# A change to a kernel

A Trainium2 kernel in raw Bass. Each change is traced through the code before it is run; then its result is given, and at the end why.

## The inputs

From the reference program:

~~~python
kernel_name = 'mk_sandwich_d2_jaxref_r8_255d4e'
~~~

The reference program's inputs, by name, type and shape:

~~~text
L0_attn_hidden_states: float32 [2, 1024, 256]
L0_attn_slope_rate: float32 [16, 1, 1]
L0_attn_w_qkv: float32 [6144, 256]
L0_attn_w_gate: float32 [2048, 256]
L0_attn_w_out: float32 [256, 2048]
L0_attn_norm_w: float32 [2048]
L0_ffn_gate_w: float32 [16, 256]
L0_ffn_w_gate_up: float32 [16, 256, 352]
L0_ffn_w_down: float32 [16, 176, 256]
L0_ffn_shared_gate_up: float32 [256, 704]
L0_ffn_shared_down: float32 [352, 256]
L1_attn_Wq: float32 [256, 256]
L1_attn_bq: float32 [256]
L1_attn_Wk: float32 [256, 32]
L1_attn_bk: float32 [32]
L1_attn_Wv: float32 [256, 32]
L1_attn_bv: float32 [32]
L1_attn_Wo: float32 [256, 256]
L1_attn_bo: float32 [256]
L1_ffn_w_gate_up: float32 [2048, 256]
L1_ffn_w_down: float32 [256, 1024]
~~~

## The kernel

This version passes the check below. Parts that the changes do not touch are left out, as marked.

~~~python
import numpy as np
import concourse.bass as bass
from concourse import mybir
from concourse.alu_op_type import AluOpType as ALU
from contextlib import ExitStack
F32 = mybir.dt.float32
F32R = mybir.dt.float32r
BF16 = mybir.dt.bfloat16
I32 = mybir.dt.int32
ACT = mybir.ActivationFunctionType
AX = mybir.AxisListType
P = 128
BATCH, SEQ, HID = 2, 1024, 256
# ... lines 14 to 16 left out
SEG = 512
SEGS = TOK // SEG
TPS = SEG // P
NH, HD = 16, 128
BLK = 32
RMS_EPS, LN_EPS = 1e-6, 1e-5
PAIRS = NH // 2
DMA = 16
def three_passes(nc, out, lhs, rhs, first=True, last=True, skip=False):
    (lh, ll), (rh, rl) = lhs, rhs
    nc.tensor.matmul(out, lh, rh, start=first, stop=False, skip_group_check=skip)
    nc.tensor.matmul(out, lh, rl, start=False, stop=False, skip_group_check=skip)
    return nc.tensor.matmul(out, ll, rh, start=False, stop=last, skip_group_check=skip)
# ... lines 30 to 48 left out
    def banks(self, n, first=0):
# ... lines 50 to 53 left out
class Chain:
    def __init__(self, eng, sem, base=0):
        self.eng, self.sem, self.base, self.n = eng, sem, base, 0
    def step(self, ins):
        self.n += 1
        ins.then_inc(self.sem, 1)
    def link(self, ins):
        self.step(ins)
        self.wait()
    def wait(self):
        self.eng.wait_ge(self.sem, self.base + self.n)
# ... lines 65 to 67 left out
        self.slopes, self.neg, self.cols = c.sb("slopes", [P, NH]), c.sb("neg", [P, NH]), c.sb("cols", [P, 1])
# ... lines 69 to 104 left out
class Norms:
    ROUNDS = SEGS + 2
    def __init__(self, c, keep, tag, y, banks, z_all=None, pool_from=SEGS + 1):
        self.pool_from, self.added, self.z_y_ready = pool_from, c.sem(f"{tag}_added"), c.sem(f"{tag}_z_y")
        self.keep, self.y, self.banks, self.z_all = keep, y, banks, z_all
        sb = lambda n, shape, dt=F32: c.sb(f"{tag}_{n}", shape, dt)
        self.stats, self.mean_var = sb("stats", [P, 2 * TPS, 6]), sb("mean_var", [P, 2 * TPS, 2])
        self.spread, self.root, self.scale, self.shift = (sb(n, [P, 2 * TPS]) for n in ("spread", "root", "scale", "shift"))
        self.z_y = sb("z_y", [P, TPS, HID]) if y is not None else None
        self.z_one = sb("z_x", [P, TPS, HID]) if z_all is None else None
        self.spread_ready, self.root_ready, self.affine_ready, self.z_x_ready, self.turned, self.high, self.low = (
            c.sem(f"{tag}_{n}") for n in ("spread", "root", "affine", "z_x", "turned", "high", "low"))
        self.first = 0 if y is not None else 1
# ... lines 118 to 123 left out
    def dve_round(self, dve, chain, r, y_wait=None, split=True):
        n = r - self.first
        if r <= SEGS:
            if self.y is not None and 1 <= r < self.pool_from:
                xs = self.tiles(self.keep.x, r - 1)
# ... lines 129 to 140 left out
            chain.wait()
            for col, _ in columns:
                chain.step(dve.bn_aggr(self.mean_var[:, col, :], self.stats[:, col, :]))
            chain.wait()
            at = self.span(r)
            dve.tensor_scalar(self.spread[:, at], self.mean_var[:, at, 1], LN_EPS, None, ALU.add).then_inc(self.spread_ready, 1)
        if r >= 2 and split:
            self.dve_low(dve, r - 2)
        if r <= SEGS:
            dve.wait_ge(self.root_ready, n + 1)
            chain.link(dve.reciprocal(self.scale[:, at], self.root[:, at]))
            dve.scalar_tensor_tensor(self.shift[:, at], self.mean_var[:, at, 0], -1.0, self.scale[:, at], ALU.mult, ALU.mult).then_inc(self.affine_ready, 1)
            if self.y is not None and r < SEGS:
# ... lines 154 to 160 left out
                chain.wait()
    def dve_low(self, dve, g):
        for k in range(KT):
            dve.wait_ge(self.high, KT * g + k + 1)
            at = slice(g * SEG, (g + 1) * SEG)
            dve.tensor_tensor(self.keep.xT_lo[:, k, at], self.banks[k][:], self.keep.xT_hi[:, k, at].bitcast(F32),
                              ALU.subtract).then_inc(self.low, 1)
    def pool_add(self, pool, r):
        pool.wait_ge(self.z_y_ready, (r - self.pool_from + 1) * TPS)
        xs = self.tiles(self.keep.x, r - 1)
        pool.tensor_tensor(xs, xs, self.z_y[:], ALU.add).then_inc(self.added, 1)
    def act_root(self, act, r, split=True):
        if r <= SEGS:
            act.wait_ge(self.spread_ready, r - self.first + 1)
            at = self.span(r)
            act.activation(self.root[:, at], self.spread[:, at], ACT.Sqrt).then_inc(self.root_ready, 1)
        if r >= 2 and split:
            self.act_high(act, r - 2)
    def act_high(self, act, g):
        for k in range(KT):
            act.wait_ge(self.turned, KT * g + k + 1)
            act.activation(self.keep.xT_hi[:, k, g * SEG:(g + 1) * SEG], self.banks[k][:], ACT.Copy).then_inc(self.high, 1)
    def act_apply(self, act, r):
        if not 1 <= r <= SEGS:
            return
        act.wait_ge(self.affine_ready, r - self.first + 1)
        for j in range(TPS):
            last = act.activation(self.z_x(r - 1)[:, j, :], self.keep.x[:, (r - 1) * TPS + j, :], ACT.Identity,
                                  scale=self.scale[:, TPS + j:TPS + j + 1], bias=self.shift[:, TPS + j:TPS + j + 1])
# ... lines 190 to 198 left out
class AttentionOutput:
# ... lines 200 to 203 left out
        self.ones_ready, self.sums, self.spread_ready, self.root_ready, self.factor_ready, self.back, self.y_ready = (
            c.sem(n) for n in ("ones", "sums", "spread", "root", "factor", "back", "y_ready"))
    def columns(self, g):
        return slice(g * TPS, (g + 1) * TPS)
    def pe_sums(self, pe, g, banks):
        pe.wait_ge(self.ones_ready, 1)
        for j in range(TPS):
            toks = slice((g * TPS + j) * P, (g * TPS + j + 1) * P)
            last = pe.matmul(banks[0][:, 2 * j:2 * j + 2], self.keep.squares[:, toks], self.ones[:], start=True, stop=True)
        last.then_inc(self.sums, 1)
    def dve_factor(self, dve, g, banks):
        at = self.columns(g)
        dve.wait_ge(self.sums, g + 1)
        dve.tensor_scalar(self.spread[:, at], banks[0][:, 0:2 * TPS].rearrange("p (t a) -> p t a", a=2)[:, :, 0],
                          1.0 / (NH * HD), RMS_EPS, ALU.mult, ALU.add).then_inc(self.spread_ready, 1)
        dve.wait_ge(self.root_ready, g + 1)
        dve.reciprocal(self.factor[:, at], self.root[:, at]).then_inc(self.factor_ready, 1)
    def act_root(self, act, g):
        at = self.columns(g)
        act.wait_ge(self.spread_ready, g + 1)
        act.activation(self.root[:, at], self.spread[:, at], ACT.Sqrt).then_inc(self.root_ready, 1)
    def pe_turn(self, pe, g, banks):
        pe.wait_ge(self.spread_ready, g + 1)
        for half in range(2):
            for i in range(2):
                for f in range(KT):
                    at = slice((2 * half + i) * P, (2 * half + i + 1) * P)
                    last = pe.transpose(banks[half][:, i * HID + f * P:i * HID + (f + 1) * P], self.keep.acc[:, g, f, at], self.keep.ident[:])
            last.then_inc(self.back, 1)
    def act_take(self, act, g, banks):
        act.wait_ge(self.factor_ready, g + 1)
        for half in range(2):
            act.wait_ge(self.back, 2 * g + half + 1)
# ... lines 237 to 240 left out
def linear_attention(nc, keep, x, slope, w_pairs, wout_pairs, norm_w, output, after):
    with Scope(nc, "lin") as c:
        raw = c.sb("raw", [P, KT, 1024])
        w_hi, w_lo = c.sb("w_hi", [P, KT, 1024], F32R), c.sb("w_lo", [P, KT, 1024], F32R)
# ... lines 245 to 254 left out
        bank = c.banks(8)
        sem = c.sem
        raw_in, raw_out_in, norm_sem = sem("raw_in"), sem("raw_out_in"), sem("norm_in")
        w_hi_done, w_lo_done, wo_done, wo_hi_done = sem("w_hi"), sem("w_lo"), sem("wo"), sem("wo_hi")
# ... lines 259 to 272 left out
        COL = {("q", 0): 0, ("k", 0): 1, ("q", 1): 2, ("k", 1): 3, ("g", 0): 4, ("g", 1): 5}
        def pe_pass(pe, hp, first, last_pass=False):
            def project(job, a, to, seg):
                cols = slice(COL[job, a] * P, (COL[job, a] + 1) * P)
                toks = slice(seg * SEG, (seg + 1) * SEG)
# ... lines 278 to 283 left out
            for seg in range(SEGS):
# ... lines 285 to 302 left out
                for b in range(2):
                    if not (first and seg <= 1):
                        pe.wait_ge(acc_sb, 2 * t - 3 + b)
                    for j in range(2):
                        toks = slice(seg * SEG + (2 * b + j) * P, seg * SEG + (2 * b + j + 1) * P)
# ... lines 308 to 323 left out
                for a in range(2):
                    pe.wait_ge(q_sb, 2 * t + 2)
                    pe.wait_ge(k_sb, 2 * t + 2)
                    for j in range(TPS):
                        cols = slice(j * P, (j + 1) * P)
# ... lines 329 to 348 left out
                for a in range(2):
# ... lines 350 to 352 left out
                    for j in range(TPS):
                        cols = slice(j * P, (j + 1) * P)
# ... lines 355 to 372 left out
        def act_split(act, hp):
            act.wait_ge(raw_in, DMA * (hp + 1))
            for f in range(KT):
                act.activation(w_hi[:, f, :], raw[:, f, :], ACT.Copy).then_inc(w_hi_done, 1)
        def act_pass(act, hp, first, last):
            for seg in range(SEGS):
                t = 4 * hp + seg
                start = first and seg == 0
                for a in range(2):
# ... lines 382 to 384 left out
                    act.activation(q[:, a, :], bank[2 * a][:], ACT.Silu).then_inc(q_sb, 1)
                    act.wait_ge(k_mm, 2 * t + 1 + a)
                    act.activation(k[:, a, :], bank[2 * a + 1][:], ACT.Silu).then_inc(k_sb, 1)
                for b in range(2):
                    act.wait_ge(v_mm, 2 * t + 1 + b)
                    act.activation(v[:, 2 * b:2 * b + 2, :, :].rearrange("p c a e -> p (c a e)"), bank[4 + b][:], ACT.Silu).then_inc(v_sb, 1)
                for a in range(2):
# ... lines 392 to 394 left out
                    act.activation(th[:, a, :], bank[6 + a][:], ACT.Tanh, scale=0.5).then_inc(th_sb, 1)
# ... lines 396 to 399 left out
                for a in range(2):
                    act.wait_ge(t_mm, 2 * t + 1 + a)
                    act.activation(kd[:, a, :], bank[a][:], ACT.Copy, scale=k_dec[:, a:a + 1]).then_inc(kd_sb, 1)
# ... lines 403 to 406 left out
                for a in range(2):
                    act.wait_ge(o_mm, 2 * t + 1 + a)
                    act.activation(o[:, a, :], bank[a][:], ACT.Copy).then_inc(o_sb, 1)
# ... lines 410 to 422 left out
        def gate(dve, chain, t):
            for a in range(2):
# ... lines 425 to 429 left out
                dve.tensor_tensor(g_lo[:, a, :], g[:, a, :], g_hi[:, a, :].bitcast(F32), ALU.subtract).then_inc(g_sb, 1)
        def dve_split(dve, hp):
            for f in range(KT):
                dve.wait_ge(w_hi_done, 2 * hp + 1 + f)
                dve.tensor_tensor(w_lo[:, f, :], raw[:, f, :], w_hi[:, f, :].bitcast(F32), ALU.subtract).then_inc(w_lo_done, 1)
        def accumulate(dve, t, seg):
            for f in range(KT):
                dve.wait_ge(w_mm, 2 * t + 1 + f)
                part = keep.acc[:, seg, f, :]
                dve.tensor_tensor(part, part, bank[4 + f][:], ALU.add).then_inc(acc_sb, 1)
        def dve_pass(dve, hp, first, last, chain, norms_chain=None):
            for seg in range(SEGS):
# ... lines 442 to 445 left out
                if seg == 0:
                    two = bass.ds(2 * hp, 2)
                    dve.wait_ge(decays.masked, 2 if first else NH)
# ... lines 449 to 452 left out
                    dve.tensor_scalar(half_norm[:], norm_in[:, two], 0.5, None, ALU.mult).then_inc(heads_sb, 1)
                    dve.wait_ge(heads_sb, hp + 1)
                for a in range(2):
                    dve.wait_ge(q_sb, 2 * t + 1 + a)
                    dve.tensor_tensor(C4(qd[:, a, :]), C4(q[:, a, :]), q_dec[:, a:a + 1, :].broadcast_to([P, TPS, P]),
                                      ALU.mult).then_inc(qd_sb, 1)
                for a in range(2):
                    dve.wait_ge(s_mm, 2 * t + 1 + a)
                    dve.tensor_tensor(C4(st[:, a, :]), C4(bank[2 + a][:]), mask[:, a:a + 1, :].broadcast_to([P, TPS, P]),
                                      ALU.mult).then_inc(st_sb, 1)
# ... lines 463 to 466 left out
                if seg == 0:
# ... lines 468 to 470 left out
                    dve.tensor_tensor(wo_lo[:], raw_out[:], wo_hi[:].bitcast(F32), ALU.subtract).then_inc(wo_done, 1)
                for a in range(2):
                    dve.wait_ge(d_mm, 2 * t + 1 + a)
                    for j in range(n_states(seg)):
# ... lines 475 to 478 left out
                        else:
                            dve.wait_ge(state_sb, states(t, seg, a, j) if j else states(t - 1, seg - 1, a, n_states(seg - 1)))
                            dve.scalar_tensor_tensor(new, state[:, a, j, :], c_dec[:, a:a + 1], grown, ALU.mult, ALU.add).then_inc(state_sb, 1)
                if last and seg:
# ... lines 483 to 485 left out
                    after.dve_round(dve, norms_chain, seg - 1, lambda half: dve.wait_ge(output.y_ready, 2 * seg - 1 + half), split=False)
                if first and seg + 1 < SEGS:
                    norms.dve_low(dve, seg + 1)
                if first and seg + 3 <= SEGS:
# ... lines 490 to 493 left out
        def pool_pass(pool, hp, first):
            for seg in range(SEGS):
                part = keep.squares[:, seg * SEG:(seg + 1) * SEG]
                for a in range(2):
# ... lines 498 to 501 left out
                    pool.tensor_tensor(part, part, sq[:, a, :], ALU.add).then_inc(squares_sb, 1)
                if first and seg == 2:
                    decays.pool_heads(pool, 2, NH)
        STEPS_FIRST, STEPS = 1 + 4 + 6 * (SEGS - 1), 4 + 6 * SEGS
        with nc.Block() as block:
            @block.sync
            def _(sp):
                decays.load(sp, slope)
                tiles = x.rearrange("b (t p) f -> p (b t) f", p=P)
                for g in range(SEGS):
                    at = slice(g * TPS, (g + 1) * TPS)
                    sp.dma_start(keep.x[:, at, :], tiles[:, at, :]).then_inc(x_in[g], DMA)
# ... lines 514 to 553 left out
            def _(act):
                norms.act_root(act, 1)
# ... lines 556 to 558 left out
                norms.act_root(act, 2, split=False)
# ... lines 560 to 574 left out
def allocate(nc, keep, c):
    keep.x = c.sb("x", [P, TT, HID])
# ... lines 577 to 579 left out
def lay_out_linear(w_qkv, w_gate, w_out, norm_w):
# ... lines 581 to 585 left out
    wo = w_out.reshape(HID, PAIRS, 2, HD).transpose(1, 3, 2, 0)
    return {"wp": np.ascontiguousarray(w), "wop": np.ascontiguousarray(wo), "nw": np.ascontiguousarray(norm_w.reshape(NH, HD).T)}
class Affine:
    def __init__(self, c, tag, used):
        sb = lambda n, shape, dt=F32: c.sb(f"{tag}_{n}", shape, dt)
        self.stats, self.mean_var = sb("stats", [P, TPS, 6]), sb("mean_var", [P, TPS, 2])
        self.var, self.scale, self.shift, self.t = (sb(n, [P, TPS]) for n in ("var", "scale", "shift", "t"))
        self.stats_ready, self.ready, self.spread_ready, self.root_ready = (c.sem(f"{tag}_{n}") for n in ("stats", "affine", "spread", "root"))
        self.used, self.power, self.powered = used, sb("power", [P, TPS]), c.sem(f"{tag}_powered")
    def statistics(self, dve, chain, tiles, g, half):
        js = (2 * half, 2 * half + 1)
        for j in js:
            chain.step(dve.bn_stats(self.stats[:, j, :], tiles[:, j, :]))
        chain.wait()
        for j in js:
            if g and j == 0:
                dve.wait_ge(self.ready, g)
            dve.bn_aggr(self.mean_var[:, j, :], self.stats[:, j, :]).then_inc(self.stats_ready, 1)
    def dve_quick_scale(self, dve, chain, g):
        dve.wait_ge(self.stats_ready, TPS * (g + 1))
        dve.tensor_scalar(self.var[:], self.mean_var[:, :, 1], LN_EPS, None, ALU.add).then_inc(self.spread_ready, 1)
        dve.wait_ge(self.root_ready, 1)
        chain.link(dve.reciprocal(self.scale[:], self.t[:]))
        dve.scalar_tensor_tensor(self.shift[:], self.mean_var[:, :, 0], -1.0, self.scale[:], ALU.mult, ALU.mult).then_inc(self.ready, 1)
    def act_root(self, act):
        act.wait_ge(self.spread_ready, 1)
        act.activation(self.t[:], self.var[:], ACT.Sqrt).then_inc(self.root_ready, 1)
    def scale_and_shift(self, eng, chain, g):
        eng.wait_ge(self.stats_ready, TPS * (g + 1))
        chain.step(eng.tensor_scalar(self.t[:], self.mean_var[:, :, 0], -1.0, None, ALU.mult))
        chain.link(eng.tensor_scalar(self.var[:], self.mean_var[:, :, 1], LN_EPS, None, ALU.add))
        if g:
            eng.wait_ge(self.used, g)
        eng.wait_ge(self.powered, 1)
        chain.link(eng.tensor_tensor(self.scale[:], self.var[:], self.power[:], ALU.pow))
        eng.tensor_tensor(self.shift[:], self.t[:], self.scale[:], ALU.mult).then_inc(self.ready, 1)
class AddNorm:
    def __init__(self, c, keep, tag, y, z=None, added=None):
        self.x, self.y = keep.x, y
        self.z = c.sb(f"{tag}_z", [P, TPS, HID])[:] if z is None else z
        self.z_ready, self.added = c.sem(f"{tag}_z"), added or c.sem(f"{tag}_added")
        self.affine = Affine(c, tag, self.z_ready)
    def statistics(self, dve, chain, g, half):
        self.affine.statistics(dve, chain, self.y[:, g * TPS:(g + 1) * TPS, :], g, half)
    def dve_apply(self, dve, chain, g):
        if g:
            dve.wait_ge(self.added, g)
        for j in range(TPS):
            last = dve.tensor_scalar(self.z[:, j, :], self.y[:, g * TPS + j, :], self.affine.mean_var[:, j, 0:1], self.affine.scale[:, j:j + 1],
                                     ALU.subtract, ALU.mult)
            chain.step(last) if j + 1 < TPS else last.then_inc(self.z_ready, 1)
        chain.wait()
    def act_apply(self, act, g):
        act.wait_ge(self.affine.ready, g + 1)
# ... lines 640 to 645 stand in the diff
        eng.tensor_tensor(xs, xs, self.z, ALU.add).then_inc(self.added, 1)
def apply(act, z, tiles, affine):
    for j in range(TPS):
        last = act.activation(z[:, j, :], tiles[:, j, :], ACT.Identity, scale=affine.scale[:, j:j + 1], bias=affine.shift[:, j:j + 1])
    return last
class TurnNorm:
    def __init__(self, c, keep, tag, z):
        self.keep, self.banks, self.z = keep, None, z
        self.z_ready, self.turned, self.high, self.low = (c.sem(f"{tag}_{n}") for n in ("z", "turned", "high", "low"))
        self.affine = Affine(c, tag, self.z_ready)
    def statistics(self, dve, chain, g, half):
        self.affine.statistics(dve, chain, self.keep.x[:, g * TPS:(g + 1) * TPS, :], g, half)
    def act_apply(self, act, g):
        act.wait_ge(self.affine.ready, g + 1)
        if g:
            act.wait_ge(self.turned, KT * g)
        apply(act, self.z, self.keep.x[:, g * TPS:(g + 1) * TPS, :], self.affine).then_inc(self.z_ready, 1)
    def pe_turn(self, pe, g):
        pe.wait_ge(self.z_ready, g + 1)
        for k in range(KT):
            if g:
                pe.wait_ge(self.low, KT * (g - 1) + k + 1)
            for j in range(TPS):
                last = pe.transpose(self.banks[k][:, j * P:(j + 1) * P], self.z[:, j, k * P:(k + 1) * P], self.keep.ident[:])
            last.then_inc(self.turned, 1)
    def act_high(self, act, g):
        for k in range(KT):
            act.wait_ge(self.turned, KT * g + k + 1)
            act.activation(self.keep.xT_hi[:, k, g * SEG:(g + 1) * SEG], self.banks[k][:], ACT.Copy).then_inc(self.high, 1)
    def dve_low(self, dve, g):
        for k in range(KT):
            dve.wait_ge(self.high, KT * g + k + 1)
            at = slice(g * SEG, (g + 1) * SEG)
            dve.tensor_tensor(self.keep.xT_lo[:, k, at], self.banks[k][:], self.keep.xT_hi[:, k, at].bitcast(F32),
                              ALU.subtract).then_inc(self.low, 1)
class Fetched:
    def __init__(self, c, widths, up, down):
        self.widths = widths
        self.raw = up.rearrange("p (k n) -> p k n", k=KT)
        self.raw_d = down.rearrange("p (j f) -> p j f", f=HID)
# ... lines 686 to 688 left out
            sp.dma_start(self.raw[:, f, :], w_up[f * P:(f + 1) * P, :]).then_inc(self.up_in, DMA)
        for j, w in enumerate(self.widths):
            start = sum(self.widths[:j])
            sp.dma_start(self.raw_d[0:w, j, :], w_down[start:start + w, :]).then_inc(self.down_in, DMA)
LOADED_PAD = 16
class SwigluWeights:
    def __init__(self, c, widths, fetched=None):
        J, W = len(widths), sum(widths)
        n_up = KT * 2 * W
        if fetched is None:
            self.loaded = c.sb("loaded", [P, n_up + J * HID + LOADED_PAD])
            fetched = Fetched(c, widths, self.loaded[:, 0:n_up], self.loaded[:, n_up:n_up + J * HID])
        self.raw, self.raw_d, self.up_in, self.down_in, self.load = fetched.raw, fetched.raw_d, fetched.up_in, fetched.down_in, fetched.load
        self.w_lo, self.w_hi = c.sb("w_lo", [P, KT, 2 * W], F32R), c.sb("w_hi", [P, KT, 2 * W], F32R)
        self.d_lo, self.d_hi = c.sb("d_lo", [P, J, HID], F32R), c.sb("d_hi", [P, J, HID], F32R)
        self.up_hi, self.down_hi, self.up_lo, self.down_lo = (c.sem(n) for n in ("up_hi", "down_hi", "up_lo", "down_lo"))
class Swiglu:
    def __init__(self, nc, c, keep, y, banks, widths, start=0, weights=None, place=None):
        self.start = start
        place = place or c
        self.nc, self.keep, self.y, self.bank, self.widths = nc, keep, y, banks, widths
        self.J, self.W = len(widths), sum(widths)
        self.starts = [sum(widths[:j]) for j in range(self.J)]
# ... lines 712 to 717 stand in the diff
        self.h_hi, self.h_lo = place.sb("h_hi", [P, 2, SEG], F32R), place.sb("h_lo", [P, 2, SEG], F32R)
        self.g_mm, self.u_mm, self.down_mm, self.silu_sb, self.h_sb, self.y_sb = (
            c.sem(n) for n in ("g_mm", "u_mm", "down_mm", "silu", "h", "y"))
    def columns(self, j):
        return [slice(b + self.starts[j], b + self.starts[j] + self.widths[j]) for b in (0, self.W)]
    def act_high(self, act, j):
        w = self.widths[j]
        act.wait_ge(self.up_in, KT * DMA)
        for cols in self.columns(j):
            act.activation(self.w_hi[:, :, cols], self.raw[:, :, cols], ACT.Copy).then_inc(self.up_hi, 1)
        act.wait_ge(self.down_in, self.J * DMA)
        act.activation(self.d_hi[0:w, j, :], self.raw_d[0:w, j, :], ACT.Copy).then_inc(self.down_hi, 1)
    def dve_low(self, dve, j):
        w = self.widths[j]
        for i, cols in enumerate(self.columns(j)):
            dve.wait_ge(self.up_hi, 2 * j + i + 1)
# ... lines 734 to 758 stand in the diff
        dve.tensor_tensor(h_lo, h, h_hi.bitcast(F32), ALU.subtract).then_inc(self.h_sb, 1)
# ... lines 760 to 773 stand in the diff
        n, w = (g - self.start) * self.J + j, self.widths[j]
        b = n % 2
        pe.wait_ge(self.h_sb, n + 1)
# ... lines 777 to 785 stand in the diff
        last.then_inc(self.down_mm, 1)
FFN = [P] * 8
def feed_forward(nc, keep, y, before, turn, fetched, out):
    with Scope(nc, "ffn") as c:
# ... lines 790 to 806 stand in the diff
                pool.memset(after.affine.power[:], -0.5).then_inc(after.affine.powered, 1)
                before.affine.scale_and_shift(pool, chain, 1)
                before.add(pool, 1)
                for g in range(SEGS):
                    if g + 1 < SEGS:
                        turn.affine.scale_and_shift(pool, chain, g + 1)
                    if g:
                        after.affine.scale_and_shift(pool, chain, g - 1)
                        after.add(pool, g - 1)
                    if g + 2 < SEGS:
                        before.affine.scale_and_shift(pool, chain, g + 2)
                        before.add(pool, g + 2)
            @block.vector
            def _(dve):
                chain = Chain(dve, own)
                net.dve_low(dve, 0)
                turn.dve_low(dve, 0)
                net.dve_low(dve, 1)
                for g in range(SEGS):
                    for j in range(J):
                        if g == 0 and j + 2 < J:
                            net.dve_low(dve, j + 2)
                        net.dve_step(dve, chain, g, j)
                        if j < 2 and g + 1 < SEGS:
                            dve.wait_ge(before.added, g + 2)
                            turn.statistics(dve, chain, g + 1, j)
                        if 2 <= j < 4 and g:
                            dve.wait_ge(net.y_sb, 2 * g)
                            after.statistics(dve, chain, g - 1, j - 2)
                        if j == 4 and g + 1 < SEGS:
# ... lines 837 to 848 stand in the diff
                turn.act_high(act, 0)
                net.act_high(act, 1)
                before.act_apply(act, 1)
                for g in range(SEGS):
                    for j in range(J):
                        if g == 0 and j + 2 < J:
                            net.act_high(act, j + 2)
                        net.act_step(act, g, j)
                        if g + 1 < SEGS:
                            if j == 2:
# ... lines 859 to 872 stand in the diff
                for g in range(SEGS):
                    pe.wait_ge(turn.low, KT * (g + 1))
                    for j in range(J):
                        net.pe_up(pe, g, j)
                        if j >= 2 or g:
                            n = g * J + j - 2
# ... lines 879 to 886 stand in the diff
SLOT_TILES += SLOT_TILES % 2
SLOTS = SLOT_TILES * P
class Router:
    def __init__(self, nc, c, keep, banks, place):
        self.nc, self.keep = nc, keep
        used = [0]
        def placed(*shape):
            n = int(np.prod(shape))
            part = place[:, used[0]:used[0] + n]
            used[0] += n
            return part if len(shape) == 1 else part.rearrange("p (a b) -> p a b", b=shape[1])
        self.logits_bank, self.turned_bank, self.ranks_bank, self.tokens_bank = banks
        self.gate = c.sb("gate", [P, KT, P])
        self.g_hi, self.g_lo = c.sb("g_hi", [P, KT, P], F32R), c.sb("g_lo", [P, KT, P], F32R)
        self.logits_T = c.sb("logits_T", [NE, TPS, P])
        full = lambda n, dt=F32: c.sb(n, [P, TT, NE], dt)
        self.score = keep.squares[:, 0:TT * NE].rearrange("p (t e) -> p t e", e=NE)
        self.key, self.rest, self.one1, self.one2 = (placed(TT, NE) for _ in range(4))
        self.top, self.total, self.best, self.where = (c.sb(n, [P, TT]) for n in ("top", "total", "best", "where"))
        self.chosen = full("chosen", BF16)
        self.before, self.every = c.sb("before", [P, P], BF16), c.sb("every", [P, P], BF16)
        self.rank_first, self.thresholds = c.sb("rank_first", [P, NE]), c.sb("thresholds", [P, NE])
        self.upto, self.counts_over = c.sb("upto", [P, NE, NE]), c.sb("counts_over", [P, NE, NE])
# ... lines 910 to 932 left out
    def pool_constants(self, pool):
        made, upto, before = self.made, self.upto, self.before
        iota = lambda out, pattern, base, mult: pool.iota(out, pattern=pattern, base=base, channel_multiplier=mult,
# ... lines 936 to 956 left out
    def dve_token_one_hot(self, dve, chain, b):
# ... lines 958 to 960 left out
        chain.step(dve.tensor_tensor(self.token_hot[b][:, :, 0, :], self.tile_hot[:], tiles(self.token_tile_no[:]), ALU.mult))
        chain.wait()
        dve.tensor_scalar(self.token_hot[b][:, :, 1, :], self.tile_hot[:], self.part_no[:, 0:1], None, ALU.mult).then_inc(self.token_hot_ready, 1)
# ... lines 964 to 971 left out
    def dve_tokens(self, dve, chain):
        dve.wait_ge(self.tokens_mm, 1)
        chain.link(dve.tensor_scalar(self.token_f[:], self.tokens_bank[:, 0:SLOT_TILES], float(P), None, ALU.mult))
        chain.link(dve.tensor_tensor(self.token_f[:], self.token_f[:], self.tokens_bank[:, SLOT_TILES:2 * SLOT_TILES], ALU.add))
        chain.link(dve.tensor_copy(self.keep.slot_token[:], self.token_f[:]))
    def act_gate(self, act):
        act.wait_ge(self.gate_in, DMA)
        act.activation(self.g_hi[:], self.gate[:], ACT.Copy).then_inc(self.gate_hi, 1)
    def dve_gate(self, dve):
        dve.wait_ge(self.gate_hi, 1)
        dve.tensor_tensor(self.g_lo[:], self.gate[:], self.g_hi[:].bitcast(F32), ALU.subtract).then_inc(self.gate_lo, 1)
    def pe_logits(self, pe, g):
        toks = slice(g * SEG, (g + 1) * SEG)
# ... lines 985 to 988 left out
        for f in range(KT):
            last = three_passes(self.nc, self.logits_bank[:], (self.g_hi[:, f, :], self.g_lo[:, f, :]),
                                (self.keep.xT_hi[:, f, toks], self.keep.xT_lo[:, f, toks]), f == 0, f == KT - 1)
        last.then_inc(self.logits_mm, 1)
    def act_logits(self, act, g):
# ... lines 994 to 996 left out
        act.activation(self.logits_T[:].rearrange("e t p -> e (t p)"), self.logits_bank[0:NE, :], ACT.Copy).then_inc(self.logits_sb, 1)
# ... lines 998 to 1004 left out
    def act_score(self, act, g):
        act.wait_ge(self.logits_T_mm, g + 1)
        act.activation(self.score[:, g * TPS:(g + 1) * TPS, :].rearrange("p t e -> p (t e)"), self.turned_bank[:, 0:TPS * NE],
                       ACT.Copy).then_inc(self.score_in, 1)
    def dve_shift(self, dve, chain):
# ... lines 1010 to 1012 left out
        dve.tensor_tensor(score[:], score[:], self.over_e(top[:]), ALU.subtract).then_inc(self.shifted, 1)
# ... lines 1014 to 1016 left out
    def dve_scores(self, dve, chain):
        score, top, total = self.score, self.top, self.total
        dve.wait_ge(self.exps, 1)
        chain.link(dve.tensor_reduce(total[:], score[:], AX.X, ALU.add))
        chain.link(dve.reciprocal(top[:], total[:]))
        chain.link(dve.tensor_tensor(score[:], score[:], self.over_e(top[:]), ALU.mult))
    def dve_choose(self, dve, chain, n):
# ... lines 1024 to 1028 left out
        chain.link(dve.tensor_tensor(key[:], key[:], self.over_t(self.rank_first[:]), ALU.mult))
        chain.link(dve.tensor_reduce(best[:], key[:], AX.X, ALU.max))
        chain.link(dve.tensor_tensor(one[:], key[:], self.over_e(best[:]), ALU.is_equal))
        if n == 0:
            chain.link(dve.scalar_tensor_tensor(self.rest[:], one[:], -2.0, self.score[:], ALU.mult, ALU.add))
        else:
            dve.tensor_tensor(self.chosen[:], self.one1[:], self.one2[:], ALU.add).then_inc(self.chosen_ready, 1)
    def pe_ranks(self, pe):
        chosen, every, bank = self.chosen, self.every, self.ranks_bank
# ... lines 1038 to 1047 left out
    def dve_slots(self, dve, chain):
# ... lines 1049 to 1055 left out
        chain.link(dve.tensor_reduce(tiles[:], counts_over[:], AX.X, ALU.add))
# ... lines 1057 to 1079 left out
def close_attention_and_route(nc, keep, y, output, norms, w_up, w_down, gate_w, tokens_x, expert_up):
    with Scope(nc, "route") as c:
        bank = c.banks(8)
# ... lines 1083 to 1085 left out
        net = Swiglu(nc, c, keep, y, bank, SHARED, weights=keep.shared)
        router = Router(nc, c, keep, (bank[4], bank[5], bank[6], bank[7]), net.weights.loaded)
        stored, own = c.sem("stored"), c.sem("own")
        L = SEGS - 1
        J = net.J
        STEPS = [(g, j) for g in range(SHARED_EARLY) for j in range(J)]
        with nc.Block() as block:
            @block.sync
            def _(sp):
# ... lines 1095 to 1099 left out
                for g in range(SEGS):
                    sp.wait_ge(norms.z_x_ready, g + 1)
                    at = slice(g * TPS, (g + 1) * TPS)
                    sp.dma_start(tiles[:, at, :], normed[:, at, :]).then_inc(stored, DMA)
                sp.wait_ge(stored, SEGS * DMA)
# ... lines 1105 to 1108 left out
            def _(dve):
# ... lines 1110 to 1114 left out
                norms.dve_round(dve, chain, L, lambda half: dve.wait_ge(output.y_ready, 2 * L + half + 1), split=False)
# ... lines 1116 to 1189 left out
def experts(nc, keep, w_down, tokens_x, sorted_y):
    with Scope(nc, "experts") as c:
# ... lines 1192 to 1198 left out
        X = 4
        xs, xT, silu, h, hT, ys = tiles(X, HID), tiles(2, KT * P), tiles(2, INNER), tiles(2, INNER), tiles(2, 2 * P), tiles(X, HID)
        xT = [a.rearrange("p (k t) -> p k t", k=KT) for a in xT]
        hT = [a[0:IH, :].rearrange("p (i t) -> p i t", i=2) for a in hT]
        bank = c.banks(8)
        down_in = c.sem("down_in")
        xs_in, stored = keep.xs_in, [c.sem(f"stored{b}") for b in range(X)]
        x_turned, xT_sb, gu_mm, silu_sb, h_sb, h_turned, hT_sb, y_mm, ys_sb = (
            c.sem(n) for n in ("x_turned", "xT", "gu_mm", "silu", "h", "h_turned", "hT", "y_mm", "ys"))
        N = SLOT_TILES
        with nc.Block() as block:
            @block.sync
            def _(sp):
                for e in range(NE):
                    sp.dma_start(down_w[:, e], w_down[e]).then_inc(down_in, DMA)
                for i in range(N):
                    sp.wait_ge(ys_sb, i + 1)
                    sp.dma_start(sorted_y[i * P:(i + 1) * P, :], ys[i % X][:]).then_inc(stored[i % X], DMA)
                for b in range(X):
                    sp.wait_ge(stored[b], len(range(b, N, X)) * DMA)
# ... lines 1219 to 1281 left out
            def _(act):
                def copy_x(i):
                    act.wait_ge(x_turned, i + 1)
                    act.activation(xT[i % 2][:].rearrange("p k t -> p (k t)"), bank[i % 2][:, 0:HID], ACT.Copy).then_inc(xT_sb, 1)
                copy_x(0)
                copy_x(1)
                for i in range(N):
# ... lines 1289 to 1291 left out
                    act.activation(silu[i % 2][:], bank[2 + i % 2][:, 0:INNER], ACT.Silu).then_inc(silu_sb, 1)
# ... lines 1293 to 1295 left out
            def _(dve):
                for i in range(N + 2):
                    if 1 <= i <= N:
# ... lines 1299 to 1302 left out
                        dve.tensor_copy(hT[n % 2][:].rearrange("p k t -> p (k t)"), bank[4 + n % 2][0:IH, 0:HID]).then_inc(hT_sb, 1)
                    if i < N:
                        dve.wait_ge(silu_sb, i + 1)
                        if i >= 2:
                            dve.wait_ge(h_turned, i - 1)
                        dve.tensor_tensor(h[i % 2][:], silu[i % 2][:], bank[2 + i % 2][:, INNER:2 * INNER], ALU.mult).then_inc(h_sb, 1)
                    if i >= 2:
                        n = i - 2
                        dve.wait_ge(y_mm, n + 1)
                        if n >= X:
                            dve.wait_ge(stored[n % X], n // X * DMA)
                        dve.tensor_copy(ys[n % X][:], bank[6 + n % 2][:, 0:HID]).then_inc(ys_sb, 1)
def moe_keep(keep, c):
# ... lines 1316 to 1322 left out
    keep.stored, keep.last_added = c.sem("stored"), c.sem("last_added")
# ... lines 1324 to 1327 left out
WH, WD, WG, WIN = 16, 16, 2, 32
# ... lines 1329 to 1332 left out
GD = WG * WD
RR = REP // 4
class WindowWeights:
# ... lines 1336 to 1342 left out
    def sp_load(self, sp, w):
# ... lines 1344 to 1350 left out
        for to, source in loads:
            sp.dma_start(to, source).then_inc(self.arrived, DMA)
    def pool_zero(self, pool):
        pool.memset(self.wkv[:], 0.0).then_inc(self.zero, 1)
    def act_high(self, act):
        act.wait_ge(self.arrived, self.loads * DMA)
        act.activation(self.wkv_hi[:], self.wkv[:], ACT.Copy).then_inc(self.split_hi, 1)
        act.activation(self.wq_hi[:], self.wq[:], ACT.Copy).then_inc(self.split_hi, 1)
    def dve_low(self, dve):
        for n, (whole, hi, lo) in enumerate(((self.wkv, self.wkv_hi, self.wkv_lo), (self.wq, self.wq_hi, self.wq_lo))):
            dve.wait_ge(self.split_hi, n + 1)
            dve.tensor_tensor(lo[:], whole[:], hi[:].bitcast(F32), ALU.subtract).then_inc(self.split_lo, 1)
USED_TILES = (SEQ // 32 * 16 + 16 + P - 1) // P
TAIL_ROWS = (SEQ // 32 * 16 + 16) % P
PER_BATCH = TT // BATCH
class GroupNorm:
    def __init__(self, c, tag, keep, y, tiles, z, turned, power, by_tile=False, by_dve=()):
        self.keep, self.y, self.tiles, self.n, self.power = keep, y, tiles, len(tiles), power
# ... lines 1369 to 1371 left out
        self.stats, self.mean_var = ({k: sb(f"{n}_{k}", [P, self.n, w]) for k in kinds} for n, w in (("stats", 6), ("mean_var", 2)))
        self.minus, self.spread, self.scale, self.shift = ({k: sb(f"{n}_{k}", [P, self.n]) for k in kinds} for n in ("minus", "spread", "scale", "shift"))
        self.known, self.affine_ready, self.z_ready = ({k: c.sem(f"{tag}_{n}_{k}") for k in kinds} for n in ("known", "affine", "z"))
        self.added, self.turned, self.high, self.low = (c.sem(f"{tag}_{n}") for n in ("added", "turned", "high", "low"))
# ... lines 1376 to 1397 left out
    def dve_apply(self, dve, k, tiles, done):
        dve.wait_ge(self.affine_ready[k], 1)
        for i in tiles:
            dve.tensor_scalar(self.part(k, i), self.source(k)[:, self.tiles[i], :], self.mean_var[k][:, i, 0:1], self.scale[k][:, i:i + 1],
                              ALU.subtract, ALU.mult).then_inc(done, 1)
    def act_apply(self, act, k, tiles):
        act.wait_ge(self.affine_ready[k], 2)
        for i in tiles:
            act.activation(self.part(k, i), self.source(k)[:, self.tiles[i], :], ACT.Identity,
                           scale=self.scale[k][:, i:i + 1], bias=self.shift[k][:, i:i + 1]).then_inc(self.z_ready[k], 1)
    def add(self, eng):
        eng.wait_ge(self.z_ready["y"], self.n)
        for first in range(0, self.n, TPS):
            count = min(TPS, self.n - first)
            xs = self.keep.x[:, self.tiles[first]:self.tiles[first] + count, :]
            eng.tensor_tensor(xs, xs, self.z["y"][first // TPS][:, 0:count, :], ALU.add).then_inc(self.added, 1)
# ... lines 1414 to 1421 left out
    def dve_x_by_tile(self, dve, chain):
        for i in range(self.n + 1):
            if i < self.n:
                dve.wait_ge(self.z_ready["y"], i + 1)
                xs = self.keep.x[:, self.tiles[i], :]
# ... lines 1427 to 1436 left out
    def columns(self):
        first = self.tiles[0] * P
# ... lines 1439 to 1452 left out
    def act_high(self, act, banks):
        at, _ = self.columns()
# ... lines 1455 to 1462 left out
    def dve_low(self, dve, banks):
        at, _ = self.columns()
# ... lines 1465 to 1467 left out
    def dve_low_tail(self, dve, bank):
        at = self.columns()[1]
# ... lines 1470 to 1473 left out
def window_attention(nc, keep, y, weights, before, turn, fetched, w):
    with Scope(nc, "tail") as c:
# ... lines 1476 to 1479 left out
        bank = c.banks(8)
# ... lines 1481 to 1489 left out
        power, powered, table = sb("power", [P, USED_TILES]), c.sem("powered"), sb("table", [P, 1])
# ... lines 1491 to 1511 left out
        s_mm, most_sb, less_sb, prob_sb, t_mm, pT_sb, o_mm, raw_o_sb, inv_sb, o_sb, y_mm, y_sb = (
            c.sem(n) for n in ("s_mm", "most", "less", "prob", "t_mm", "pT", "o_mm", "raw_o", "inv", "o", "y_mm", "y_done"))
        k_moved, q_moved = keep.k_moved, [c.sem(f"q_moved{n}") for n in range(BATCH * RR)]
        HALF = USED // 2
# ... lines 1516 to 1533 left out
        def value_blocks(b):
            for half in range(2):
                for g in range(WG):
                    at = (half * WG + g) * WIN
# ... lines 1538 to 1540 left out
        with nc.Block() as block:
            @block.sync
            def _(sp):
                weights.sp_load(sp, w)
                sp.wait_ge(k_zero, 1)
                for b in range(BATCH):
                    sp.wait_ge(kv_sb, 2 * b + 2)
                    for half in range(2):
                        for g in range(WG):
                            at = b * 2 * GD + half * GD + g * WD
# ... lines 1551 to 1604 left out
            def _(dve):
# ... lines 1606 to 1618 left out
                def arrange(n, part):
                    dve.wait_ge(q_moved[n], 8 * DMA)
                    to, source = arranged(n, part)
# ... lines 1622 to 1704 left out
            def _(act):
# ... lines 1706 to 1730 left out
                def arrange(n, part):
                    act.wait_ge(q_moved[n], 8 * DMA)
                    to, source = arranged(n, part)
# ... lines 1734 to 1804 left out
            def _(pe):
                def project(to, w_hi, w_lo, cols, b, n):
                    toks = slice(b * SEQ + n * HALF, b * SEQ + (n + 1) * HALF)
# ... lines 1808 to 1846 left out
                for i in range(NJ + 7):
                    if i < NJ:
# ... lines 1849 to 1857 left out
                        for j in range(4):
                            at = slice((mq * 4 + j) * WIN, (mq * 4 + j + 1) * WIN)
# ... lines 1860 to 1911 left out
def build_program(nc, a, out, tokens_x, sorted_y):
    keep = Keep()
    with Scope(nc, "keep") as whole:
# ... lines 1915 to 1917 left out
        with Scope(nc, "linear_out") as c:
# ... lines 1919 to 1921 left out
            after = Norms(c, keep, "after", y, None, normed)
# ... lines 1923 to 1932 left out
                before, turn = AddNorm(c_window, keep, "before", y), TurnNorm(c_window, keep, "turn", c_window.sb("turn_z", [P, TPS, HID])[:])
# ... lines 1934 to 1958 left out
~~~

## The check

Each version is built for the chip and then run in the instruction-level simulator with its race detector on. The run must end, and the outputs must be finite and agree with the reference within bounds. A version can fail by a data race, a semaphore race, a deadlock, NaN or inf, wrong values, a read of memory that it has not written, or a refusal by the build. The simulator fills memory that was never written with NaN and refuses most reads of bytes that still belong to an earlier tile.

## Change 1, to the kernel above

~~~diff
--- before.py
+++ after.py
@@ -640,6 +640,22 @@
         if g:
             act.wait_ge(self.added, g)
         apply(act, self.z, self.y[:, g * TPS:(g + 1) * TPS, :], self.affine).then_inc(self.z_ready, 1)
+    def act_root_half(self, act, h):
+        at = slice(2 * h, 2 * h + 2)
+        act.wait_ge(self.affine.spread_ready, h + 1)
+        act.activation(self.affine.t[:, at], self.affine.var[:, at], ACT.Sqrt).then_inc(self.affine.root_ready, 1)
+    def dve_finish_half(self, dve, chain, g, h):
+        a, at = self.affine, slice(2 * h, 2 * h + 2)
+        dve.wait_ge(a.stats_ready, TPS * g + 2 * h + 2)
+        dve.tensor_scalar(a.var[:, at], a.mean_var[:, at, 1], LN_EPS, None, ALU.add).then_inc(a.spread_ready, 1)
+        dve.wait_ge(a.root_ready, h + 1)
+        chain.link(dve.reciprocal(a.scale[:, at], a.t[:, at]))
+        dve.wait_ge(self.added, g + h)
+        for j in range(2 * h, 2 * h + 2):
+            chain.step(dve.tensor_scalar(self.z[:, j, :], self.y[:, g * TPS + j, :], a.mean_var[:, j, 0:1], a.scale[:, j:j + 1], ALU.subtract, ALU.mult))
+        chain.wait()
+        xs = self.x[:, g * TPS + 2 * h:g * TPS + 2 * h + 2, :]
+        dve.tensor_tensor(xs, xs, self.z[:, at, :], ALU.add).then_inc(self.added, 1)
     def add(self, eng, g):
         eng.wait_ge(self.z_ready, g + 1)
         xs = self.x[:, g * TPS:(g + 1) * TPS, :]
@@ -712,6 +728,7 @@
         J, W = self.J, self.W
         self.weights = w = weights or SwigluWeights(c, widths)
         self.split_before = False
+        self.parts = {g: (g * TPS, TPS) for g in range(SEGS)}
         self.raw, self.raw_d, self.w_lo, self.w_hi, self.d_lo, self.d_hi = w.raw, w.raw_d, w.w_lo, w.w_hi, w.d_lo, w.d_hi
         self.up_in, self.down_in, self.up_hi, self.down_hi, self.up_lo, self.down_lo = w.up_in, w.down_in, w.up_hi, w.down_hi, w.up_lo, w.down_lo
         self.silu, self.h = c.sb("silu", [P, 2, SEG]), c.sb("h", [P, 2, SEG])
@@ -734,25 +751,30 @@
             dve.tensor_tensor(self.w_lo[:, :, cols], self.raw[:, :, cols], self.w_hi[:, :, cols].bitcast(F32), ALU.subtract).then_inc(self.up_lo, 1)
         dve.wait_ge(self.down_hi, j + 1)
         dve.tensor_tensor(self.d_lo[0:w, j, :], self.raw_d[0:w, j, :], self.d_hi[0:w, j, :].bitcast(F32), ALU.subtract).then_inc(self.down_lo, 1)
+    def tokens(self, g):
+        first, count = self.parts[g]
+        return slice(first * P, (first + count) * P), slice(0, count * P)
     def act_step(self, act, g, j):
         n, w = (g - self.start) * self.J + j, self.widths[j]
         b = n % 2
+        _, wide = self.tokens(g)
         act.wait_ge(self.g_mm, n + 1)
         if n >= 2:
             act.wait_ge(self.h_sb, n - 1)
-        act.activation(self.silu[0:w, b, :], self.bank[b][0:w, :], ACT.Silu).then_inc(self.silu_sb, 1)
+        act.activation(self.silu[0:w, b, wide], self.bank[b][0:w, wide], ACT.Silu).then_inc(self.silu_sb, 1)
     def act_output(self, act, g):
         act.wait_ge(self.down_mm, (g - self.start + 1) * self.J)
-        for i in range(2):
-            t = g * TPS + 2 * i
-            act.activation(self.y[:, t:t + 2, :].rearrange("p t f -> p (t f)"), self.bank[4 + i][:], ACT.Copy).then_inc(self.y_sb, 1)
+        first, count = self.parts[g]
+        for t in range(first, first + count, 2):
+            act.activation(self.y[:, t:t + 2, :].rearrange("p t f -> p (t f)"), self.bank[4 + t % TPS // 2][:], ACT.Copy).then_inc(self.y_sb, 1)
     def dve_step(self, dve, chain, g, j):
         n, w = (g - self.start) * self.J + j, self.widths[j]
         b = n % 2
-        h, h_hi, h_lo = (a[0:w, b, :] for a in (self.h, self.h_hi, self.h_lo))
+        _, wide = self.tokens(g)
+        h, h_hi, h_lo = (a[0:w, b, wide] for a in (self.h, self.h_hi, self.h_lo))
         dve.wait_ge(self.silu_sb, n + 1)
         dve.wait_ge(self.u_mm, n + 1)
-        chain.link(dve.tensor_tensor(h, self.silu[0:w, b, :], self.bank[2 + b][0:w, :], ALU.mult))
+        chain.link(dve.tensor_tensor(h, self.silu[0:w, b, wide], self.bank[2 + b][0:w, wide], ALU.mult))
         if n >= 2:
             dve.wait_ge(self.down_mm, n - 1)
         chain.link(dve.tensor_copy(h_hi, h))
@@ -760,14 +782,14 @@
     def pe_up(self, pe, g, j):
         n, w = (g - self.start) * self.J + j, self.widths[j]
         b = n % 2
-        toks = slice(g * SEG, (g + 1) * SEG)
+        toks, wide = self.tokens(g)
         if g == self.start and not self.split_before:
             pe.wait_ge(self.up_lo, 2 * j + 2)
         if n >= 2:
             pe.wait_ge(self.h_sb, n - 1)
         for cols, to, sem in zip(self.columns(j), (self.bank[b], self.bank[2 + b]), (self.g_mm, self.u_mm)):
             for f in range(KT):
-                last = three_passes(self.nc, to[0:w, :], (self.w_hi[:, f, cols], self.w_lo[:, f, cols]),
+                last = three_passes(self.nc, to[0:w, wide], (self.w_hi[:, f, cols], self.w_lo[:, f, cols]),
                                     (self.keep.xT_hi[:, f, toks], self.keep.xT_lo[:, f, toks]), f == 0, f == KT - 1)
             last.then_inc(sem, 1)
     def pe_down(self, pe, g, j):
@@ -777,9 +799,10 @@
         if g == self.start and not self.split_before:
             pe.wait_ge(self.down_lo, j + 1)
         if g > self.start and j == 0:
-            pe.wait_ge(self.y_sb, 2 * (g - self.start))
-        for t in range(TPS):
-            to = self.bank[4 + t // 2][:, t % 2 * HID:(t % 2 + 1) * HID]
+            pe.wait_ge(self.y_sb, 2 * min(g - self.start, SEGS - 1 - self.start))
+        first, count = self.parts[g]
+        for t in range(count):
+            to = self.bank[4 + (first + t) % TPS // 2][:, t % 2 * HID:(t % 2 + 1) * HID]
             toks = slice(t * P, (t + 1) * P)
             last = three_passes(self.nc, to, (self.h_hi[0:w, b, toks], self.h_lo[0:w, b, toks]), (self.d_hi[0:w, j, :], self.d_lo[0:w, j, :]),
                                 j == 0 and t % 2 == 0, j == self.J - 1, skip=True)
@@ -790,17 +813,20 @@
         bank = c.banks(8)
         net = Swiglu(nc, c, keep, y, bank, FFN, weights=SwigluWeights(c, FFN, fetched))
         turn.banks = bank[6:8]
+        LAST = SEGS - 1
+        net.parts[LAST], net.parts[LAST + 1] = (LAST * TPS, 2), (LAST * TPS + 2, 2)
         after = AddNorm(c, keep, "after", y, keep.spare, keep.last_added)
         own, pool_own, stored = c.sem("own"), c.sem("pool_own"), keep.stored
         J = net.J
         with nc.Block() as block:
             @block.sync
             def _(sp):
-                for g in range(SEGS):
+                for g in range(SEGS + 1):
                     sp.wait_ge(after.added, g + 1)
-                    at = slice(g * TPS, (g + 1) * TPS)
+                    first, count = net.parts[g]
+                    at = slice(first, first + count)
                     sp.dma_start(out[:, at, :], keep.x[:, at, :]).then_inc(stored, DMA)
-                sp.wait_ge(stored, SEGS * DMA)
+                sp.wait_ge(stored, (SEGS + 1) * DMA)
             @block.gpsimd
             def _(pool):
                 chain = Chain(pool, pool_own)
@@ -837,12 +863,16 @@
                             turn.dve_low(dve, g + 1)
                         if 5 <= j < 7 and g + 2 < SEGS:
                             before.statistics(dve, chain, g + 2, j - 5)
-                for half in range(2):
-                    dve.wait_ge(net.y_sb, 2 * SEGS - 1 + half)
-                    after.statistics(dve, chain, SEGS - 1, half)
-                after.affine.dve_quick_scale(dve, chain, SEGS - 1)
-                after.dve_apply(dve, chain, SEGS - 1)
-                after.add(dve, SEGS - 1)
+                for j in range(J):
+                    net.dve_step(dve, chain, SEGS, j)
+                    if j == 3:
+                        dve.wait_ge(net.y_sb, 2 * LAST + 1)
+                        after.statistics(dve, chain, LAST, 0)
+                    if j == 5:
+                        after.dve_finish_half(dve, chain, LAST, 0)
+                dve.wait_ge(net.y_sb, 2 * LAST + 2)
+                after.statistics(dve, chain, LAST, 1)
+                after.dve_finish_half(dve, chain, LAST, 1)
             @block.scalar
             def _(act):
                 net.act_high(act, 0)
@@ -859,14 +889,20 @@
                                 turn.act_apply(act, g + 1)
                             if j == 3:
                                 turn.act_high(act, g + 1)
-                        if j == 4 and g:
+                        if j == (4 if g < LAST else J - 1) and g:
                             after.act_apply(act, g - 1)
                         if j == 1 and g:
                             net.act_output(act, g - 1)
                         if j == 7 and g + 2 < SEGS:
                             before.act_apply(act, g + 2)
-                net.act_output(act, SEGS - 1)
-                after.affine.act_root(act)
+                for j in range(J):
+                    net.act_step(act, SEGS, j)
+                    if j == 1:
+                        net.act_output(act, LAST)
+                    if j == 4:
+                        after.act_root_half(act, 0)
+                net.act_output(act, SEGS)
+                after.act_root_half(act, 1)
             @block.tensor
             def _(pe):
                 turn.pe_turn(pe, 0)
@@ -879,8 +915,12 @@
                             net.pe_down(pe, n // J, n % J)
                         if j == 3 and g + 1 < SEGS:
                             turn.pe_turn(pe, g + 1)
+                for j in range(J):
+                    net.pe_up(pe, SEGS, j)
+                    n = SEGS * J + j - 2
+                    net.pe_down(pe, n // J, n % J)
                 for j in (J - 2, J - 1):
-                    net.pe_down(pe, SEGS - 1, j)
+                    net.pe_down(pe, SEGS, j)
 NE, TOP, INNER = 16, 2, 176
 IH = INNER // 2
 SLOT_TILES = (TOP * TOK + NE * (P - 1)) // P
~~~

### Trace

1. Hunks in order.
- AddNorm gains `act_root_half` and `dve_finish_half`. They touch `affine.var`, `t`, `scale`, `mean_var`, `z`, `x`, and `spread_ready`, `root_ready`, `stats_ready`, `added`.
- Swiglu gains `self.parts` and `tokens(g)`.
- `act_step`, `dve_step` and `pe_up` use `wide` column ranges of banks 0 to 3 and of silu and h.
- `act_output` and `pe_down` pick bank 4 or 5 from the absolute tile number, and `pe_down`'s y_sb wait gets a `min`.
- feed_forward sets parts 3 and 4, and sync makes five stores.
- The vector tail becomes a fifth round of steps, with the statistics and two half finishes inside or after it.
- The scalar queue moves `after.act_apply` of group 2 to j = 7, and gets a fifth round with `act_root_half` at j = 4.
- The tensor queue gets a fifth round and a new ending.

2. Constants. BATCH*SEQ is 2048 tokens. The TOK line is left out, but `TT // BATCH` and `"b (t p) f -> p (b t) f"` agree with TOK = 2048, so SEGS = 4 and TPS = 4. FFN has 8 widths, so J = 8 and LAST = 3. Parts 0 to 2 are (0,4), (4,4), (8,4). Part 3 is (12,2) and part 4 is (14,2). Tokens run 1536:1792 and 1792:2048, with wide = 0:256 in both, inside the 2048 columns of xT_hi and the 512 of h.

3. Do the output banks of parts 3 and 4 overlap? In `pe_down`, part 3 has (12+t)%4//2 = 0, giving bank 4. Part 4 has (14+t)%4//2 = 1, giving bank 5. `act_output` reads t = 12 from bank 4 and t = 14 from bank 5, the same choice. The start flag falls on local t = 0, once in each bank, so `first_mm` clears only its own bank. The Trainium skill's PSUM page limits the clear to the 2 KiB bank written.

4. Is the `min` wait enough for part 4? At g = 4 it asks y_sb >= 2*min(4,3) = 6. Bank 5 was last read by `act_output(2)`, whose second increment makes y_sb 6. Part 3 never uses bank 5. The wait covers it, and for g <= 3 the value is the old one.

5. y_sb counts: groups 0 to 2 give 6, part 3 gives 7, part 4 gives 8. The vector queue waits for `2 * LAST + 1` = 7 and `2 * LAST + 2` = 8. down_mm reaches 32 after `pe_down(3,7)` and 40 at the end. `act_output(3)` waits for 32 and `act_output(4)` for 40. All of these match.

6. The tensor fifth round: j = 0 gives n = 30, so `pe_down(3,6)`. j = 1 gives (3,7), j = 2 gives (4,0), j = 7 gives (4,5), and the ending supplies (4,6) and (4,7). `pe_up(4,0)` has n = 32 and needs h_sb >= 31. `pe_up(4,7)` has n = 39 and needs h_sb >= 38. The tensor queue can therefore run one or two steps ahead of the vector queue, as in earlier rounds.

7. Added counts. The gpsimd queue adds groups 0, 1 and 2, giving 3. `dve_finish_half` waits for 3 + h, then increments to 4 and 5. Sync waits for 1 to 5 and stores `first:first+count`, all 16 tiles, with a final wait of 5*16. Because the vector queue waits for 3 before its first increment, no count can be met by a different mix.

8. Buffers of the first half. `statistics(LAST, 0)` waits for ready >= 3 before overwriting mean_var, and the gpsimd reads of mean_var, var and t for group 2 end before that. stats_ready is 14 after half 0, as `TPS * g + 2 * h + 2` asks. z is rewritten only after added >= 3, which follows the gpsimd read of z. scale is rewritten after root_ready >= 1, and the root sits behind `act_apply(2)` on the strict FIFO scalar queue.

9. Does moving `act_apply(2)` to j = 7 of g = 3 starve anything? It needs ready >= 3, so stats_ready 12. That comes from vector steps j = 2 and 3 of g = 3, which need y_sb 6 from `act_output(2)` at scalar j = 1. The chain closes without step 7.

10. Now the two tails are interleaved, scalar queue first. In the fifth round each trip issues `net.act_step(act, SEGS, j)`, which ends with silu_sb + 1. After four rounds silu_sb is 32. j = 0 makes it 33, j = 1 makes it 34, followed by `act_output(LAST)`. j = 2, 3 and 4 make it 35, 36 and 37. Then `if j == 4: after.act_root_half(act, 0)` waits with `act.wait_ge(self.affine.spread_ready, h + 1)`, that is for 1.

11. Who raises spread_ready of `after.affine` to 1? In the printed code it is `dve_quick_scale`, no longer called for `after` here, and `dve_finish_half`. `scale_and_shift` on gpsimd does not touch it. So only `dve_finish_half(dve, chain, LAST, 0)` can do so, and it stands under `if j == 5` after `net.dve_step(dve, chain, SEGS, j)`.

12. What does that vector step need? `dve_step(4, 5)` has n = 4*8 + 5 = 37 and waits `dve.wait_ge(self.silu_sb, n + 1)`, that is silu_sb >= 38. The 38th increment is `act_step(4, 5)`, which the scalar queue issues after the blocked wait of `act_root_half(0)`. Does any other instruction raise silu_sb in this net? Only `act_step` does, once per step.

13. So the scalar queue holds at spread_ready >= 1 with silu_sb at 37, while the vector queue holds at silu_sb >= 38 with spread_ready at 0. An engine's queue is in program order, so neither can pass its wait. Vector work at j = 3 does not break the cycle: `after.statistics(dve, chain, LAST, 0)` raises only the chain and stats_ready.

14. Do the other queues stop as well? `pe_up(4,5)` has n = 37, needs h_sb >= 36 and has it from vector step (4,3). `pe_up(4,6)` needs h_sb >= 37, which step (4,4) gives, then `pe_down(4,4)` runs on the same 37. `pe_up(4,7)` needs 38, which step (4,5) never gives. Sync gets added = 3 from gpsimd and waits for 4.

15. The second half, had it been reached: spread_ready 2 is raised by `dve_finish_half(..., 1)` after y_sb 8, and `act_root_half(1)` follows `act_output(4)`. That order holds, so only the first half has the cycle.

16. Weighing: banks, parts, counters and reuse of z, scale and mean_var all hold on the printed lines, with no earlier fault found. The cycle between `act_root_half(0)` at scalar j = 4 and `dve_finish_half(..., 0)` behind vector step j = 5 depends on no timing and occurs on every schedule. The forecast is a deadlock in the last round of the feed-forward block.

Verdict before the run: it deadlocks (chance of passing: 2 in 100).

### Result

The version deadlocked.

~~~text
DeadlockException: Deadlock detected!
simulate(): machine quiescent with 41 timeline(s) still parked — deadlock:
  core 0 I-10192: parked on SemWait { wait: SyncWait { sync_type: semaphore, id: 230, ant_name: Some("ffn_silu"), wait_mode: sem_ge_imm, wait_value: Some(38), wait_reg: None }, receive_overhead_ns: 11 }
  core 0 I-10473: parked on SemWait { wait: SyncWait { sync_type: semaphore, id: 199, ant_name: Some("ffn_after_spread"), wait_mode: sem_ge_imm, wait_value: Some(1), wait_reg: None }, receive_overhead_ns: 8 }
  core 0 I-11464: parked on SemWait { wait: SyncWait { sync_type: semaphore, id: 229, ant_name: Some("ffn_h"), wait_mode: sem_ge_imm, wait_value: Some(38), wait_reg: None }, receive_overhead_ns: 29 }
~~~

## Trying a fix

Steps 10 to 14 found it: `ffn_after_spread` >= 1 is `act_root_half(act, 0)`, `ffn_silu` >= 38 is `dve_step(4, 5)`, and `ffn_h` >= 38 is `pe_up(4, 7)`. The root must follow `act_step(4, 5)`; moving it there leaves the vector order alone.

~~~diff
--- before.py
+++ after.py
@@ -900,5 +900,5 @@
                     if j == 1:
                         net.act_output(act, LAST)
-                    if j == 4:
+                    if j == 5:
                         after.act_root_half(act, 0)
                 net.act_output(act, SEGS)
~~~

The scalar queue now raises silu_sb to 38 before it waits for spread_ready. `dve_step(4, 5)` needs u_mm 38 and down_mm 36, which the tensor queue gives before it needs h_sb 38. The vector queue then raises spread_ready and receives the root without `act_step(4, 6)`. No count or space changes. What remains is a fault the deadlock hid, likely only in left-out uses of `keep.stored` or `keep.last_added`. Chance of passing: 88 in 100.

The patched version passed the check.

The pass confirms that raising silu_sb to 38 before the wait for spread_ready breaks the cycle, and it showed no second fault; nothing was run on a chip. The patch cures the fault; the first half's root comes one step later. The forecast's remark on `keep.stored` and `keep.last_added` guessed at left-out uses.

## Why change 1 failed

Each queue takes its waits in program order, as the code and the message show, so two waits that need each other never end. Before the change the scalar queue reached `after.affine.act_root(act)` only after its last step and last `act_output`, so no step was queued behind that wait. A chip would hang too, since the Trainium skill's page on debugging hangs names unsatisfiable semaphore waits as a cause.

The trace in hindsight. Steps 10 to 13 decided it, and step 14 also predicted the third parked wait. These steps hold. Step 2 inferred TOK, and from it SEGS, around a left-out line; silu_sb 38 as the sixth step of round five agrees with SEGS = 4 and J = 8. The bank choice, the `min` wait and the five stores of steps 3 to 7 stand unchanged in the patched version, which passed in the simulator.

To carry over. When a wait is placed among other work on a queue, write down for it the instruction on the other queue that raises its count, and in a loop the index, and check that this instruction does not sit behind a wait that needs, directly or through a third queue, something that the waiting queue has yet to issue.
